# A change to a kernel

A Trainium2 kernel in raw Bass. Each change is traced through the code before it is run; then its result is given, and at the end why.

## The inputs

From the reference program:

~~~python
kernel_name = 'mk_xattn_ffn_d2_seqx_r4_99bfd0'
~~~

The reference program's inputs, by name, type and shape:

~~~text
x: float32 [8, 256, 256]
ctx_1024: float32 [8, 256, 256]
L0_xattn_in_proj_w: float32 [768, 256]
L0_xattn_in_proj_b: float32 [768]
L0_xattn_out_w: float32 [256, 256]
L0_xattn_out_b: float32 [256]
L0_ffn_router_w: float32 [16, 256]
L0_ffn_gate_up_w: float32 [16, 256, 512]
L0_ffn_down_w: float32 [16, 256, 256]
L0_ffn_shared_gate_w: float32 [512, 256]
L0_ffn_shared_up_w: float32 [512, 256]
L0_ffn_shared_down_w: float32 [256, 512]
L1_xattn_Wq: float32 [256, 256]
L1_xattn_bq: float32 [256]
L1_xattn_Wk: float32 [256, 256]
L1_xattn_bk: float32 [256]
L1_xattn_Wv: float32 [256, 256]
L1_xattn_bv: float32 [256]
L1_xattn_Wo: float32 [256, 256]
L1_xattn_bo: float32 [256]
L1_ffn_W_router: float32 [256, 8]
L1_ffn_b_router: float32 [8]
L1_ffn_W1: float32 [8, 256, 1024]
L1_ffn_b1: float32 [8, 1024]
L1_ffn_W2: float32 [8, 1024, 256]
L1_ffn_b2: float32 [8, 256]
~~~

## The kernel

This version passes the check below. Parts that the changes do not touch are left out, as marked.

~~~python
from contextlib import ExitStack
import concourse.bass as bass
from concourse import mybir
def xattn_moe_program(nc, a, out):
    F32, BF16, F16 = mybir.dt.float32, mybir.dt.bfloat16, mybir.dt.float16
    U32, I32 = mybir.dt.uint32, mybir.dt.int32
    ALU, ACT, AX = mybir.AluOpType, mybir.ActivationFunctionType, mybir.AxisListType
    ds = bass.ds
    P = 128
    N, D = a["x"].shape
    T = N // P
    KD = D // P
    TC = 4
    CW = TC * P
# ... lines 15 to 23 stand in the diff
    KV = [1, 2]
    NE = [16, 8]
    NS = [48, 39]
# ... lines 27 to 31 left out
    UPW = [512, 1024]
    HK = [2, 8]
# ... lines 34 to 38 left out
    WS = 64.0
# ... lines 40 to 44 left out
    with ctx:
        def sb(name, shape, dt=F32):
            return ctx.enter_context(nc.sbuf_tensor(name, shape, dt))
        def sem(name):
# ... lines 49 to 56 stand in the diff
        consts = sb("consts", list(a["consts"].shape))
        ident, ltri, ones = consts[:, 0:P], consts[:, P:2 * P], consts[:, 2 * P:3 * P]
        iota_e = consts[:, 3 * P:3 * P + 16]
# ... lines 60 to 84 stand in the diff
        hid = arena4[:, 1536:2560]
        gate_act = [arena4[:, 2048 + 256 * u:2304 + 256 * u] for u in range(2)]
# ... lines 87 to 100 left out
        staged1 = [place(1, FREE[1] - 1 - q % AHEAD) if q < AHEAD + 3 else (xn_buf, xnT_buf, arena4)[(q - AHEAD - 3) % 3][:, 0:PCOL[1]] for q in range(PIECES)]
# ... lines 102 to 109 stand in the diff
        stats = sb("stats", [P, TC, 6])
# ... lines 111 to 117 stand in the diff
        attT = sb("attT", [P, KD, P])
        logits = sb("logits", [P, T, 16])
        top = sb("top", [P, T, 8])
        top_i = sb("top_i", [P, T, 8], U32)
        idx_f = sb("idx_f", [P, 2, T, 1])
        hot1, hot2, hot, cnt, run0, run1 = (arena4[:, 2560 + 256 * i:2560 + 256 * (i + 1)] for i in range(6))
# ... lines 124 to 132 left out
        gates = sb("gates", [P, T, 2])
        gap = sb("gap", [P, T])
        bank = ctx.enter_context(nc.psum_tensor("bank", [P, 8, 512], F32))
        trT = bank[:, 0:2]
        kP, vP, qP = bank[:, 2:4], bank[:, 4:6], bank[:, 6:8]
        mx = [bank[:, 0], bank[:, 1]]
        sc = [bank[:, 2:4], bank[:, 4:6]]
        attP, misc = bank[:, 6], bank[:, 7]
        rP = [bank[:, 2], bank[:, 3]]
        posP, cntP = bank[:, 4], bank[:, 5]
        sgP, suP = [bank[:, 0], bank[:, 1]], [bank[:, 2], bank[:, 3]]
        sdP = bank[:, 6:8]
# ... lines 145 to 160 stand in the diff
            s["w_staged"] = [sem(f"w_staged{u}_{l}") for u in range(AHEAD + 1 if l else 3)]
            for n in ("rows_in", "y_stored") + (("b1_in", "b2_in") if l else ()):
                s[n] = [sem(f"{n}{u}_{l}") for u in range(2)]
            s["gathered"] = [sem(f"gathered{g}_{l}") for g in range(2)]
            return s
        B = [block_sems(l) for l in range(2)]
        sh = {n: sem(f"sh_{n}") for n in ("w_in", "xT_kept", "gu_mm", "act", "hid", "d_mm", "x")}
        class Steps:
            def __init__(self, eng, s, start=0):
                self.eng, self.sem, self.start, self.n = eng, s, start, 0
            def then(self, ins):
                self.n += 1
                ins.then_inc(self.sem, 1)
                self.eng.wait_ge(self.sem, self.start + self.n)
        def after(eng, s, count):
            if not (isinstance(count, int) and count <= 0):
                eng.wait_ge(s, count)
# ... lines 178 to 186 left out
        def in_all_pairs(eng, n, step):
            step(0, 0)
            step(1, 1)
            with eng.Fori(1, n // 2 - 1) as j:
                for u in range(2):
                    step(j * 2 + u, u)
            for i in range(n // 2 * 2 - 2, n):
# ... lines 194 to 231 stand in the diff
                    after(sp, s["v_mm"], c - 1)
                    sp.dma_start(ctxT[u], a["ctxT"].rearrange("(k p) t -> p k t", p=P)[:, :, ds(c * CW, CW)]).then_inc(s["ctx_in"][u], 16)
# ... lines 234 to 258 stand in the diff
                s = B[l]
                sp.wait_ge(s["x_att"], T)
                if l:
                    load_weights1(0, AHEAD)
                def step(c, u):
                    sp.wait_ge(s["xn_ready"], NC + c + 1)
                    sp.dma_start(xn_all[l][:, ds(c * TC, TC)].rearrange("p t d -> p (t d)"),
                                 xn[u].rearrange("p t d -> p (t d)")).then_inc(s["xn_kept"], 16)
                    if l == 0:
                        sp.wait_ge(s["xT_ready"], NC + c + 1)
                        sp.dma_start(xnT_all[:, :, ds(c * CW, CW)], xnT[u]).then_inc(sh["xT_kept"], 16)
                        if c == NC - 1:
                            sp.wait_ge(s["tr_mm"], 2 * NC)
                            sp.dma_start(sh_gate, a["sh_gate"].rearrange("(k p) n -> p k n", p=P)).then_inc(sh["w_in"], 16)
                            sp.wait_ge(s["r_mm"], c)
                            sp.dma_start(sh_down, a["sh_down"].rearrange("(k p) n -> p k n", p=P)).then_inc(sh["w_in"], 16)
                        sp.wait_ge(sh["xT_kept"], c * 16 + 16)
                    sp.wait_ge(s["xn_kept"], c * 16 + 16)
                    if l == 0 and c == NC - 1:
                        sp.dma_start(sh_up, a["sh_up"].rearrange("(k p) n -> p k n", p=P)).then_inc(sh["w_in"], 16)
# ... lines 279 to 302 left out
            def experts(l):
# ... lines 304 to 306 left out
                def step(i, u):
                    if l == 1:
                        e = sp.value_load(expert[0:1, ds(i, 1)], min_val=0, max_val=NE[l] - 1)
                        after(sp, s["hid_a"], (i - 1) * 2)
                        sp.dma_start(b1_col[u], a["exp_b1"][ds(e, 1)].rearrange("o p k -> p (o k)")).then_inc(s["b1_in"][u], 16)
                    if not (isinstance(i, int) and i < 2):
                        store_rows(i - 2, u)
                    if l == 1:
                        sp.dma_start(b2_row[u], a["exp_b2"][ds(e, 1)].to_broadcast([P, D])).then_inc(s["b2_in"][u], 16)
                def store_rows(i, u):
                    sp.wait_ge(s["y_ready"], i + 1)
                    sp.dma_start(slot_out[l][ds(i * P, P), :], y_rows[u]).then_inc(s["y_stored"][u], 16)
# ... lines 319 to 328 stand in the diff
                project(l)
                attend(l)
# ... lines 331 to 336 stand in the diff
            for g in range(GROUPS):
                sp.wait_ge(B[1]["x_ffn"], (g + 1) * T // GROUPS)
                of_group = slice(g * T // GROUPS, (g + 1) * T // GROUPS)
                sp.dma_start(out.rearrange("(t p) d -> p t d", p=P)[:, of_group], x_res[:, of_group]).then_inc(once["out_stored"], 16)
            sp.wait_ge(once["out_stored"], GROUPS * 16)
        @block.tensor
        def _(pe):
# ... lines 344 to 355 stand in the diff
                    last.then_inc(s["k_mm"], 1)
                    pe.wait_ge(s["xn_ready"], c + 1)
# ... lines 358 to 363 left out
                    for t in range(TC):
                        for k in range(KD):
                            last = mm(vP[:, t // 2, (t % 2) * D:(t % 2 + 1) * D], ctxT[u][:, k, t * P:(t + 1) * P], wv[:, k],
# ... lines 367 to 373 stand in the diff
                    last.then_inc(s["q_mm"], 1)
                in_chunks(step)
            def attend(l):
                s = B[l]
                KW = KV[l]
                NM = 4 * KW
                HM = H // NM
                NP = 2 * KW
# ... lines 382 to 395 stand in the diff
                    after(pe, s["x_att"], i - 2)
                    tr(misc[0:H, 0:P], neg_max[u][:], ident).then_inc(s["nmt_mm"], 1)
# ... lines 398 to 409 stand in the diff
                        after(pe, s["raw_ready"], i)
                    pe.wait_ge(s["exp_done"], i * NP + (half + 1) * KW)
# ... lines 412 to 436 left out
                def step(i, u):
# ... lines 438 to 453 left out
                    if left > 1:
# ... lines 455 to 463 stand in the diff
                maxima(1, 0, NM)
# ... lines 465 to 469 left out
            def route(l):
                s, E = B[l], NE[l]
# ... lines 472 to 478 left out
                def step(c, u):
                    if c + 1 < NC:
                        turn_tokens(c + 1, 1 - u)
                    pe.wait_ge(s["xT_ready"], NC + c + 1)
                    after(pe, s["lg_ready"], c - 1)
                    for t in range(TC):
                        for k in range(KD):
                            last = mm(rP[u][:, t * E:(t + 1) * E], xnT[u][:, k, t * P:(t + 1) * P], router_w[:, k, 0:E],
                                      start=k == 0, stop=k == KD - 1)
                    last.then_inc(s["r_mm"], 1)
                turn_tokens(0, 0)
                in_chunks(step)
            def dispatch(l):
# ... lines 492 to 498 stand in the diff
                    pe.wait_ge(sh["w_in"], 3 * 16)
                    pe.wait_ge(sh["xT_kept"], NC * 16)
                    pe.wait_ge(s["lg_ready"], NC)
                    pe.wait_ge(s["xT_ready"], 2 * NC)
# ... lines 503 to 517 left out
            def experts(l):
                s, S = B[l], NS[l]
                UB, KW = UPW[l] // P, HK[l]
# ... lines 521 to 626 left out
                e_last = experts_of(S - 1, 1)[0]
# ... lines 628 to 634 stand in the diff
                route(l)
# ... lines 636 to 643 left out
        def _(act):
            fn = nc.scalar.activation
            def project(l):
                s = B[l]
                def root(c):
                    act.wait_ge(s["var_ready"], c + 1)
# ... lines 650 to 669 stand in the diff
                s = B[l]
                KW = KV[l]
                NP = 2 * KW
                def step(i, u):
                    first = isinstance(i, int) and i == 0
                    for p in range(NP):
                        half = p // KW
                        act.wait_ge(s["sc_mm"], i * NP + p + 1)
                        if KW == 1:
                            after(act, s["pv_mm"], 2 * (i - 2) + half + 1)
                            dst = probs[2 * u + half]
# ... lines 681 to 687 stand in the diff
                    after(act, s["ott_mm"], i)
                    fn(att_raw[:], attP, ACT.Copy).then_inc(s["raw_ready"], 1)
                def copy_attention(i):
                    act.wait_ge(s["at_mm"], i + 1)
                    after(act, s["op_mm"], i)
# ... lines 693 to 703 stand in the diff
                def root(c):
                    act.wait_ge(s["var_ready"], NC + c + 1)
                    fn(std[:], var_eps[:], ACT.Sqrt).then_inc(s["sd_ready"], 1)
                def step(c, u):
                    if c + 1 < NC:
                        root(c + 1)
                    act.wait_ge(s["tr_mm"], NC + c + 1)
                    after(act, s["r_mm"], c - 1)
                    if l == 0:
                        after(act, sh["xT_kept"], (c - 1) * 16)
                    fn(xnT[u], trT, ACT.Copy).then_inc(s["xT_ready"], 1)
                    if l:
                        cut_all_high1(c, c + 1)
                if l:
                    act.wait_ge(s["x_att"], T)
                root(0)
                in_chunks(step)
            def make_gates(l):
# ... lines 722 to 730 stand in the diff
                    after(act, sh["hid"], c * SHB + m - 1)
                    fn(hid[:, (m % 2) * 512:(m % 2 + 1) * 512], sgP[m % 2], ACT.Silu).then_inc(sh["act"], 1)
# ... lines 733 to 759 left out
                def step(i, u):
                    if not (isinstance(i, int) and i + 2 >= S):
                        row_parts(0, i + 2, u)
                    if not (isinstance(i, int) and i + 1 >= S):
                        gate(i + 1, 1 - u)
# ... lines 765 to 772 left out
            def experts1():
                s, S = B[1], NS[1]
                def step(i, u):
                    if not (isinstance(i, int) and i + 2 >= S):
                        row_parts(1, i + 2, u)
                    if not (isinstance(i, int) and i + 1 >= S):
                        hidden(i + 1, 1 - u)
                def hidden(i, u):
                    act.wait_ge(s["b1_in"][u], (i // 2 + 1) * 16)
                    for half in range(2):
                        act.wait_ge(s["up_mm"], 2 * i + half + 1)
                        after(act, s["hidT_ready"], 4 * (i - 1) + 2 * half + 2)
                        for k in range(half * 4, half * 4 + 4):
                            last = fn(hid[:, k * P:(k + 1) * P], upP[u][:, half, (k % 4) * P:(k % 4 + 1) * P], ACT.Relu,
                                      bias=b1_col[u][:, k:k + 1], scale=1 / WS)
                        last.then_inc(s["hid_a"], 1)
                row_parts(1, 0, 0)
# ... lines 790 to 799 stand in the diff
                make_gates(l)
                if l == 0:
                    act.wait_ge(B[0]["x_att"], T)
# ... lines 803 to 808 left out
        def _(dve):
            v = nc.vector
            own = [Steps(dve, B[l]["step"]) for l in range(2)]
            def normalise(l, c, u, chain, n, free):
# ... lines 813 to 818 left out
                v.tensor_scalar(var_eps[:], mean_var[:, :, 1], EPS, None, ALU.add).then_inc(B[l]["var_ready"], 1)
# ... lines 820 to 822 left out
                for t in range(TC):
                    last = v.tensor_scalar(xn[u][:, t], x_res[:, ds(c * TC + t, 1)].rearrange("p o d -> p (o d)"),
                                           mean_var[:, t, 0:1], rstd[:, t:t + 1], ALU.subtract, ALU.mult)
# ... lines 826 to 846 stand in the diff
                                               vP[:, t // 2, (t % 2) * D:(t % 2 + 1) * D].rearrange("p (h d) -> p h d", h=H),
                                               bvo[:, 0].rearrange("p (h d) -> p h d", h=H), ALU.add)
# ... lines 849 to 860 stand in the diff
                KW = KV[l]
                NM = 4 * KW
                HM = H // NM
                def maxima(i, u, lo, hi):
# ... lines 865 to 876 stand in the diff
                    v.reciprocal(inv_den[:], sums[:, :, HD:V1]).then_inc(s["norm_step"], 1)
# ... lines 878 to 881 left out
                def add(i):
                    dve.wait_ge(s["op_mm"], i + 1)
                    x = x_res[:, ds(i, 1)].rearrange("p o d -> p (o d)")
                    v.tensor_tensor(x, misc[:, 0:D], x, ALU.add).then_inc(s["x_att"], 1)
                def step(i, u):
                    first, left = isinstance(i, int) and i == 0, T - 1 - i if isinstance(i, int) else T
                    if left > 0:
                        keep_maxima(i + 1)
                    if left > 1:
                        maxima(i + 2, u, 0, SPREAD[l][1])
                    if not first:
                        divide(i - 1)
                    if left > 1:
                        maxima(i + 2, u, SPREAD[l][1], SPREAD[l][2 * KW + 1])
                    if not first:
# ... lines 897 to 903 stand in the diff
                keep_maxima(0)
                maxima(1, 1, 0, NM)
                in_all_pairs(dve, T, step)
                divide(T - 1)
# ... lines 908 to 914 stand in the diff
                        after(dve, s["xn_kept"], (c - 1) * 16)
                    normalise(l, c, u, chain, NC + c, free)
                def step(c, u):
                    if c + 1 < NC:
                        prepare(c + 1, 1 - u)
                    if l:
                        cut_low(1, c)
                    dve.wait_ge(s["r_mm"], c + 1)
                    v.tensor_tensor(logits[:, ds(c * TC, TC), 0:E], rP[u][:, 0:TC * E].rearrange("p (t e) -> p t e", t=TC),
                                    router_b[:, 0:E].rearrange("p (o e) -> p o e", o=1).to_broadcast([P, TC, E]),
                                    ALU.add).then_inc(s["lg_ready"], 1)
                    dve.wait_ge(s["lg_ready"], c + 1)
                    for t in range(c * TC, (c + 1) * TC):
                        last = v.max(top[:, t], logits[:, t, 0:E])
                    chain.then(last)
                    for t in range(c * TC, (c + 1) * TC):
                        last = v.max_index(top_i[:, t], top[:, t], logits[:, t, 0:E])
                    chain.then(last)
# ... lines 933 to 935 left out
            def dispatch(l):
                s, E, S = B[l], NE[l], NS[l]
# ... lines 938 to 944 left out
                    v.tensor_copy(idx_f[:, 1], top_i[:, :, 1:2]).then_inc(s["routed"], 1)
                    dve.wait_ge(s["routed"], 1)
                else:
                    chain.then(v.tensor_copy(idx_f[:, 0], top_i[:, :, 0:1]))
                    chain.then(v.tensor_copy(idx_f[:, 1], top_i[:, :, 1:2]))
                    v.tensor_tensor(gap[:], top[:, :, 1], top[:, :, 0], ALU.subtract).then_inc(s["routed"], 1)
                v.tensor_tensor(h1, over_t(iota_e[:, 0:E]), idx_f[:, 0].to_broadcast([P, T, E]), ALU.is_equal)
                chain.then(v.tensor_tensor(h2, over_t(iota_e[:, 0:E]), idx_f[:, 1].to_broadcast([P, T, E]), ALU.is_equal))
# ... lines 953 to 959 stand in the diff
                    v.tensor_copy(dst[:, 0:d], src[:, 0:d])
                    chain.then(v.tensor_tensor(dst[:, d:T], src[:, d:T], src[:, 0:T - d], ALU.add))
                    src, dst = dst, (r1 if dst is r0 else r0)
# ... lines 963 to 966 left out
                src, dst = tiles_e, end0
                for d in STEPS(E):
                    v.tensor_copy(dst[:, 0:d], src[:, 0:d])
                    chain.then(v.tensor_tensor(dst[:, d:E], src[:, d:E], src[:, 0:E - d], ALU.add))
                    src, dst = dst, (end1 if dst is end0 else end0)
# ... lines 972 to 987 left out
                for i, h in enumerate((h1, h2)):
                    chain.then(v.tensor_tensor(cn, h, other, ALU.mult))
# ... lines 990 to 996 stand in the diff
                    chain.then(v.tensor_tensor(gates[:, :, 1], gates[:, :, 0], gap[:], ALU.mult))
# ... lines 998 to 1028 left out
                    v.tensor_scalar(y_rows[u], yP[u], 1 / (WS * HS[0]), None, ALU.mult).then_inc(s["y_ready"], 1)
# ... lines 1030 to 1052 left out
                def step(i, u):
                    if not (isinstance(i, int) and i + 2 >= S):
                        row_parts(l, i + 2, u)
                    if not (isinstance(i, int) and i < 1):
                        keep_result(l, i - 1, 1 - u)
                    if not (isinstance(i, int) and i + 1 >= S):
                        hidden(i + 1, 1 - u)
# ... lines 1060 to 1062 left out
                in_all_pairs(dve, S, step)
                keep_result(l, S - 1, (S - 1) % 2)
# ... lines 1065 to 1071 stand in the diff
                        last = v.scalar_tensor_tensor(out=x_res[:, t], in0=y_got[:, t, i], scalar=gates[:, t, i:i + 1],
                                                      in1=x_res[:, t], op0=ALU.mult, op1=ALU.add)
                        if i == 1:
                            last.then_inc(s["x_ffn"], 1)
# ... lines 1076 to 1082 stand in the diff
                route(l)
# ... lines 1084 to 1091 left out
            for g in range(GROUPS):
# ... lines 1093 to 1105 stand in the diff
                    pool.tensor_tensor(x, x, bvo[:, 1:2].to_broadcast([P, TC, D]), ALU.add).then_inc(s["bo_added"], 1)
                in_pairs(pool, NC, add_bias)
# ... lines 1108 to 1113 stand in the diff
                pool.wait_ge(s["xn_kept"], NC * 16)
                pool.wait_ge(s["routed"], 3)
# ... lines 1116 to 1121 left out
                def load_rows(i, u):
                    after(pool, s["xt_mm"], i - 1)
                    pool.dma_start(rows[u], slot_in[ds(i * P, P), :]).then_inc(s["rows_in"][u], 16)
                in_all_pairs(pool, NS[l], load_rows)
# ... lines 1126 to 1132 stand in the diff
                        for i in range(2):
# ... lines 1134 to 1175 left out
~~~

## The check

Each version is built for the chip and then run in the instruction-level simulator with its race detector on. The run must end, and the outputs must be finite and agree with the reference within bounds. A version can fail by a data race, a semaphore race, a deadlock, NaN or inf, wrong values, a read of memory that it has not written, or a refusal by the build. The simulator fills memory that was never written with NaN and refuses most reads of bytes that still belong to an earlier tile.

## Change 1, to the kernel above

~~~diff
--- before.py
+++ after.py
@@ -15,9 +15,12 @@
     NC = T // TC
     H, HD = 16, 16
     HB = P // HD
-    PARTS = 3
-    QK = [(0, 0), (0, 1), (1, 0), (1, 1), (0, 2), (2, 0)]
+    PARTS = 2
+    QK = [(0, 0), (0, 1), (1, 0)]
     KR = len(QK) * HD
+    AS = 16.0
+    SHIFT = 32768.0
+    STACKS = 2 * len(QK)
     SCALE = float(HD) ** -0.5
     EPS = 1e-5
     V1 = HD + 1
@@ -49,8 +52,6 @@
             return ctx.enter_context(nc.semaphore(name))
         def dram(name, shape, dt):
             return nc.dram_tensor(name, shape, dt, kind="Internal").ap()
-        q_parts_d = [dram(f"q_parts_d{l}", (NC, P, PARTS, KD, CW), BF16) for l in range(2)]
-        k_parts_d = [dram(f"k_parts_d{l}", (NC, P, PARTS, KD, CW), BF16) for l in range(2)]
         slot_in = dram("slot_in", (NS[0] * P, D), F32)
         slot_out = [dram(f"slot_out{l}", (NS[l] * P, D), F32) for l in range(2)]
         x_res = sb("x_res", [P, T, D])
@@ -60,25 +61,21 @@
         iota_c = consts[:, 3 * P + 16:3 * P + 32]
         iota_s = consts[:, 3 * P + 32:3 * P + 32 + 48]
         arena = sb("arena", [P, 38656])
-        k_stack = arena[:, 0:16384].bitcast(BF16).rearrange("p (h t) -> p h t", h=H)
-        q_stack = arena[:, 16384:24576].bitcast(BF16).rearrange("p (h t) -> p h t", h=H)
+        k_stack, q_stack = (arena[:, w:w + 8192].bitcast(F16).rearrange("p (h t) -> p h t", h=H // 2) for w in (0, 8192))
+        k_parts, q_parts = ([arena[:, w + 1024 * u:w + 1024 * (u + 1)].bitcast(F16).rearrange("p (s m t) -> p s m t", s=PARTS, m=KD)
+                             for u in range(2)] for w in (16384, 18432))
         arena2, arena3, arena4 = arena[:, 24576:28672], arena[:, 28672:33024], arena[:, 33024:38656]
         wts_bytes = arena[:, :].bitcast(mybir.dt.uint8)
         wts = [arena[:, 0:PIECES * PCOL[l]].bitcast(F16).rearrange("p (q c) -> p q c", c=PCOL[l]) for l in range(2)]
         keep_at = [20480, 28672]
         xn_all = [arena[:, w:w + T * D].rearrange("p (t d) -> p t d", t=T) for w in keep_at]
         FREE = [keep_at[l] // PCOL[l] for l in range(2)]
-        y_got = arena[:, 16384:16384 + 2 * T * D].rearrange("p (t s d) -> p t s d", t=T, s=2)
-        qf = arena2[:, 0:1024].rearrange("p (m t) -> p m t", m=KD)
-        kf = arena2[:, 1024:2048].rearrange("p (m t) -> p m t", m=KD)
-        rest = arena2[:, 2048:3072].rearrange("p (m t) -> p m t", m=KD)
+        y_got = arena[:, 20480:20480 + 2 * T * D].rearrange("p (t s d) -> p t s d", t=T, s=2)
         probs = [arena2[:, 1024 * i:1024 * (i + 1)] for i in range(4)]
         sh_hid = [arena2[:, 2048 * u:2048 * (u + 1)].rearrange("p (m t) -> p m t", m=SHB) for u in range(2)]
         v_all = arena3[:, 0:T * H * V1].rearrange("p (t h c) -> p t h c", t=T, h=H)
         xnT_all = arena3[:, 0:KD * N].rearrange("p (k t) -> p k t", k=KD)
         ctxT = [arena4[:, 1024 * u:1024 * (u + 1)].rearrange("p (k t) -> p k t", k=KD) for u in range(2)]
-        q_parts = arena4[:, 2048:3584].bitcast(BF16).rearrange("p (s m t) -> p s m t", s=PARTS, m=KD)
-        k_parts = arena4[:, 3584:5120].bitcast(BF16).rearrange("p (s m t) -> p s m t", s=PARTS, m=KD)
         rows = [arena4[:, 256 * u:256 * (u + 1)] for u in range(2)]
         rowsT = [[arena4[:, 512 + 128 * (2 * u + part):640 + 128 * (2 * u + part)].bitcast(F16).rearrange("p (k t) -> p k t", k=KD)
                   for part in range(2)] for u in range(2)]
@@ -102,8 +99,11 @@
         staged = [staged0, staged1]
         stager = [q - AHEAD if AHEAD <= q < AHEAD + 3 else q - 3 if q >= AHEAD + 6 else -1 for q in range(PIECES)]
         att_w = sb("att_w", [P, 4, KD, D])
-        wq, wk, wv, wo = (att_w[:, i] for i in range(4))
-        bqk = sb("bqk", [P, 2, KD])
+        wv, wo = att_w[:, 2], att_w[:, 3]
+        wqk = arena4[:, 2048:3072].rearrange("p (w k d) -> p w k d", w=2, k=KD)
+        wq, wk = wqk[:, 0], wqk[:, 1]
+        bqk_raw, bqk = sb("bqk_raw", [P, 2, KD]), sb("bqk", [P, 2, KD])
+        far = arena4[0:16, 3072:3584].bitcast(F16)
         bvo = sb("bvo", [P, 2, D])
         router_w = sb("router_w", [P, KD, 16])
         router_b = sb("router_b", [P, 16])
@@ -111,7 +111,7 @@
         mean_var = sb("mean_var", [P, TC, 2])
         var_eps, std, rstd = (sb(n, [P, TC]) for n in ("var_eps", "std", "rstd"))
         neg_max = [sb(f"neg_max{u}", [P, H]) for u in range(2)]
-        neg_maxT = sb("neg_maxT", [H, P], BF16)
+        neg_maxT = sb("neg_maxT", [H, P], F16)
         att_raw = sb("att_raw", [P, 512])
         inv_den = sb("inv_den", [P, H, 1])
         att = sb("att", [P, D])
@@ -145,16 +145,18 @@
         upP = [bank[:, 2 * u:2 * u + 2] for u in range(2)]
         yP = [bank[:, 4 + u, 0:D] for u in range(2)]
         rowsTP = [bank[:, 6 + u, 0:D] for u in range(2)]
-        once = {n: sem(n) for n in ("inputs_in", "zeros_set", "slots_zeroed", "out_stored")}
+        once = {n: sem(n) for n in ("consts_in", "zeros_set", "ones_set", "far_set", "far_in", "w_in", "wqk_ready", "gates_ready", "cnt_mm", "slots_zeroed", "out_stored")}
+        x_in = [sem(f"x_in{c}") for c in range(min(NC, 2))]
         def block_sems(l):
-            names = """w_in var_ready sd_ready xn_ready bo_added k_mm v_mm tr_mm q_mm kf_ready xT_ready qf_ready
-                kparts_ready qparts_ready v_ready ones_set k_stored q_stored k_in q_in chunk_step
+            names = """var_ready sd_ready xn_ready bo_added k_mm v_mm tr_mm q_mm k_hi xT_ready q_hi
+                kparts_ready qparts_ready v_ready chunk_step
                 max_mm max_read nmt_mm nm_ready shift_in sc_mm exp_done pv_mm raw_ready ott_mm norm_step
                 norm_done at_mm atT_ready op_mm x_att
                 r_mm lg_ready xn_kept
-                step routed cnt_mm gates_ready scattered
+                step routed scattered
                 w_hi w_lo xt_mm rows_hi rowsT_ready up_mm hid_a hidT_ready dn_mm y_ready x_ffn""".split()
             s = {n: sem(f"{n}_{l}") for n in names}
+            s["k_in"], s["q_in"] = ([sem(f"{n}_in{u}_{l}") for u in range(2)] for n in "kq")
             s["ctx_in"] = [sem(f"ctx_in{u}_{l}") for u in range(2)]
             if l == 0:
                 s["hid_v"] = sem("hid_v_0")
@@ -194,38 +196,39 @@
                 step(i, i % 2)
         def least(x, top):
             return min(x, top) if isinstance(x, int) else x
-        def stack(queue, dst, parts_d, c, which, column, s_in):
-            src = parts_d[ds(c, 1)].rearrange("o (h r) s m t -> r (o s m) h t", r=HD)
-            for b, pair in enumerate(QK):
-                for m in range(KD):
-                    queue.dma_start(dst[HD * b:HD * (b + 1), HB * m:HB * (m + 1), ds(column, CW)],
-                                    src[:, pair[which] * KD + m]).then_inc(s_in, 16)
-        def load_queries(queue, l, c):
+        def group_rows(h, n):
+            g = h % 8 // 4
+            return slice(64 * g, 64 * g + n)
+        def at(h):
+            return h % 4 * 2 + h // 8
+        def column(h):
+            return h % 8 // 4 * 8 + at(h)
+        def stack(queue, dst, parts, c, which, s_in):
+            for g in range(2):
+                for b, pair in enumerate(QK):
+                    queue.dma_start(dst[64 * g + HD * b:64 * g + HD * (b + 1), :, ds(c * CW, CW)],
+                                    parts[64 * g:64 * g + 64, pair[which]]).then_inc(s_in, 16)
+        def stacked(eng, s_in, c):
+            for u in range(2):
+                if c >= u:
+                    eng.wait_ge(s_in[u], ((c - u) // 2 + 1) * STACKS * 16)
+        W_IN = 8 * 16
+        def load_attention_weights(queue, l):
             s = B[l]
-            if c >= 2:
-                queue.wait_ge(s["sc_mm"], (c - 1) * TC * 2 * KV[l])
-            after(queue, s["q_in"], c * len(QK) * KD * 16)
-            queue.wait_ge(s["q_stored"], c * 16 + 16)
-            stack(queue, q_stack, q_parts_d[l], c, 0, (c % 2) * CW, s["q_in"])
+            w = a[f"att_w{l}"].rearrange("(q p) n -> p q n", p=P)
+            queue.dma_start(att_w[:, 0:2].rearrange("p w k n -> p (w k) n"), w[:, 0:2 * KD]).then_inc(once["w_in"], 16)
+            for g in range(2):
+                queue.dma_start(bqk_raw[64 * g:64 * g + 64].rearrange("p b m -> p (b m)"),
+                                a[f"bqk{l}"][64 * g:64 * g + 64].rearrange("(s r) c -> r s c", s=4)).then_inc(once["w_in"], 16)
+            queue.dma_start(att_w[:, 2:4].rearrange("p w k n -> p (w k) n"), w[:, 2 * KD:4 * KD]).then_inc(once["w_in"], 16)
+            for i in range(2):
+                queue.dma_start(bvo[:, i], a[f"bvo{l}"][i:i + 1, :].to_broadcast([P, D])).then_inc(once["w_in"], 16)
+            queue.dma_start(router_w[:, :, 0:NE[l]],
+                            a[f"router_w{l}"].rearrange("(k p) e -> p k e", p=P)).then_inc(once["w_in"], 16)
+            queue.dma_start(router_b[:, 0:NE[l]], a[f"router_b{l}"].to_broadcast([P, NE[l]])).then_inc(once["w_in"], 16)
         block = ctx.enter_context(nc.Block())
         @block.sync
         def _(sp):
-            def load_attention_weights(l):
-                s = B[l]
-                if l:
-                    sp.wait_ge(B[0]["x_att"], T)
-                    sp.wait_ge(B[0]["lg_ready"], NC)
-                sp.dma_start(att_w[:].rearrange("p w k n -> p (w k) n"),
-                             a[f"att_w{l}"].rearrange("(q p) n -> p q n", p=P)).then_inc(s["w_in"], 16)
-                sp.dma_start(bqk[:].rearrange("p b m -> p (b m)"), a[f"bqk{l}"]).then_inc(s["w_in"], 16)
-                for i in range(2):
-                    sp.dma_start(bvo[:, i], a[f"bvo{l}"][i:i + 1, :].to_broadcast([P, D])).then_inc(s["w_in"], 16)
-                sp.dma_start(router_w[:, :, 0:NE[l]],
-                             a[f"router_w{l}"].rearrange("(k p) e -> p k e", p=P)).then_inc(s["w_in"], 16)
-                sp.dma_start(router_b[:, 0:NE[l]], a[f"router_b{l}"].to_broadcast([P, NE[l]])).then_inc(s["w_in"], 16)
-            def store_parts(parts_d, c, parts, s_stored):
-                sp.dma_start(parts_d[ds(c, 1)].rearrange("o p s m t -> p (o s m t)"),
-                             parts.rearrange("p s m t -> p (s m t)")).then_inc(s_stored, 16)
             def project(l):
                 s = B[l]
                 def load_context(c, u):
@@ -234,25 +237,25 @@
                 def step(c, u):
                     if c + 1 < NC:
                         load_context(c + 1, 1 - u)
-                    else:
-                        if l:
-                            sp.wait_ge(B[0]["x_ffn"], T)
-                        load_queries(sp, l, 0)
                     sp.wait_ge(s["kparts_ready"], c + 1)
-                    store_parts(k_parts_d[l], c, k_parts, s["k_stored"])
-                    sp.wait_ge(s["k_stored"], c * 16 + 16)
-                    sp.wait_ge(s["k_in"], (c * len(QK) * KD + 1) * 16)
-                    stack(sp, k_stack, k_parts_d[l], c, 1, c * CW, s["k_in"])
+                    stack(sp, k_stack, k_parts[u], c, 1, s["k_in"][u])
                     sp.wait_ge(s["qparts_ready"], c + 1)
-                    store_parts(q_parts_d[l], c, q_parts, s["q_stored"])
+                    stack(sp, q_stack, q_parts[u], c, 0, s["q_in"][u])
                 load_context(0, 0)
-                sp.dma_start(k_stack[KR:KR + 1].rearrange("o h t -> o (h t)"), a["ones_row"].bitcast(BF16)).then_inc(s["k_in"], 16)
+                if l == 0:
+                    for c in range(1, NC):
+                        load_x(c)
+                sp.wait_ge(once["far_set"], l + 1)
+                for g in range(2):
+                    sp.dma_start(k_stack[64 * g + KR:64 * g + KR + 1].rearrange("o h t -> o (h t)"), far).then_inc(once["far_in"], 16)
                 in_chunks(step)
             def attend(l):
                 s = B[l]
                 def place_shift(i):
                     sp.wait_ge(s["nm_ready"], i + 1)
-                    sp.dma_start(q_stack[KR:KR + 1, :, ds((i % (2 * TC)) * P, P)], neg_maxT[:]).then_inc(s["shift_in"], 16)
+                    for g in range(2):
+                        sp.dma_start(q_stack[64 * g + KR:64 * g + KR + 1, :, ds(i * P, P)],
+                                     neg_maxT[8 * g:8 * g + 8]).then_inc(s["shift_in"], 16)
                 for i in range(T):
                     place_shift(i)
             def route(l):
@@ -319,10 +322,12 @@
                 in_all_pairs(sp, S, step)
                 for i in range(S - 2, S):
                     store_rows(i, i % 2)
-            sp.dma_start(x_res[:], a["x"].rearrange("(t p) d -> p t d", p=P)).then_inc(once["inputs_in"], 16)
-            sp.dma_start(consts[:], a["consts"]).then_inc(once["inputs_in"], 16)
+            def load_x(c):
+                of_chunk = slice(c * TC, (c + 1) * TC)
+                sp.dma_start(x_res[:, of_chunk], a["x"].rearrange("(t p) d -> p t d", p=P)[:, of_chunk]).then_inc(x_in[min(c, 1)], 16)
+            load_x(0)
+            sp.dma_start(consts[:], a["consts"]).then_inc(once["consts_in"], 16)
             for l in range(2):
-                load_attention_weights(l)
                 if l:
                     for u in range(2):
                         sp.wait_ge(B[0]["y_stored"][u], NS[0] // 2 * 16)
@@ -331,6 +336,7 @@
                 route(l)
                 if l == 0:
                     load_weights0()
+                    load_attention_weights(sp, 1)
                 else:
                     load_weights1(AHEAD, PIECES)
                 experts(l)
@@ -344,12 +350,12 @@
             mm, tr = nc.tensor.matmul, nc.tensor.transpose
             def project(l):
                 s = B[l]
-                pe.wait_ge(s["w_in"], 6 * 16)
+                pe.wait_ge(once["wqk_ready"], (l + 1) * 2)
                 if l:
                     pe.wait_ge(B[0]["y_ready"], NS[0])
                 def step(c, u):
                     pe.wait_ge(s["ctx_in"][u], (c // 2 + 1) * 16)
-                    after(pe, s["kf_ready"], c)
+                    after(pe, s["kparts_ready"], c)
                     for m in range(KD):
                         for k in range(KD):
                             last = mm(kP[:, m], wk[:, k, m * P:(m + 1) * P], ctxT[u][:, k], start=k == 0, stop=k == KD - 1)
@@ -367,7 +373,7 @@
                                       start=k == 0, stop=k == KD - 1)
                     last.then_inc(s["v_mm"], 1)
                     pe.wait_ge(s["xT_ready"], c + 1)
-                    after(pe, s["qf_ready"], c)
+                    after(pe, s["qparts_ready"], c)
                     for m in range(KD):
                         for k in range(KD):
                             last = mm(qP[:, m], wq[:, k, m * P:(m + 1) * P], xnT[u][:, k], start=k == 0, stop=k == KD - 1)
@@ -382,14 +388,14 @@
                 keys = lambda i: i * P if KW == 1 else (i // 2) * (2 * P)
                 def maxima(i, lo, hi):
                     if lo == 0:
-                        pe.wait_ge(s["k_in"], ((i // TC + 1) * len(QK) * KD + 1) * 16)
-                        pe.wait_ge(s["q_in"], (i // TC + 1) * len(QK) * KD * 16)
+                        stacked(pe, s["k_in"], i // TC)
+                        stacked(pe, s["q_in"], i // TC)
                     for m in range(lo, hi):
                         after(pe, s["max_read"], i * NM + m - 1)
                         for hh in range(HM):
                             h = m * HM + hh
-                            last = mm(mx[m % 2][:, hh * KW * P:(hh + 1) * KW * P], q_stack[0:KR, h, ds((i % (2 * TC)) * P, P)],
-                                      k_stack[0:KR, h, ds(keys(i), KW * P)], start=True, stop=True)
+                            last = mm(mx[m % 2][:, hh * KW * P:(hh + 1) * KW * P], q_stack[group_rows(h, KR), at(h), ds(i * P, P)],
+                                      k_stack[group_rows(h, KR), at(h), ds(keys(i), KW * P)], start=True, stop=True)
                         last.then_inc(s["max_mm"], 1)
                 def turn_maxima(i, u):
                     pe.wait_ge(s["max_read"], (i + 1) * NM)
@@ -398,12 +404,14 @@
                 def scores(i, p):
                     half, kv = p // KW, p % KW
                     if p == 0:
-                        pe.wait_ge(s["shift_in"], (i + 1) * 16)
+                        if i == 0:
+                            pe.wait_ge(once["far_in"], (l + 1) * 2 * 16)
+                        pe.wait_ge(s["shift_in"], (i + 1) * 2 * 16)
                     after(pe, s["exp_done"], i * NP + p - 1)
-                    for hh in range(8):
+                    for hh in (0, 4, 1, 5, 2, 6, 3, 7):
                         h = half * 8 + hh
-                        last = mm(sc[p % 2][:, hh // 4, (hh % 4) * P:(hh % 4 + 1) * P], k_stack[0:KR + 1, h, ds(keys(i) + kv * P, P)],
-                                  q_stack[0:KR + 1, h, ds((i % (2 * TC)) * P, P)], start=True, stop=True)
+                        last = mm(sc[p % 2][:, hh // 4, (hh % 4) * P:(hh % 4 + 1) * P], k_stack[group_rows(h, KR + 1), at(h), ds(keys(i) + kv * P, P)],
+                                  q_stack[group_rows(h, KR + 1), at(h), ds(i * P, P)], start=True, stop=True)
                     last.then_inc(s["sc_mm"], 1)
                 def values(i, u, half):
                     if half == 0:
@@ -455,9 +463,9 @@
                         maxima(i + 2, SPREAD[l][NP + 1], NM)
                     values(i, u, 1)
                 pe.wait_ge(s["xT_ready"], NC)
-                pe.wait_ge(s["kf_ready"], NC)
+                pe.wait_ge(s["kparts_ready"], NC)
                 pe.wait_ge(s["v_ready"], NC)
-                pe.wait_ge(s["qf_ready"], NC)
+                pe.wait_ge(s["qparts_ready"], NC)
                 pe.wait_ge(s["v_ready"], NC + 1)
                 maxima(0, 0, NM)
                 turn_maxima(0, 0)
@@ -492,7 +500,7 @@
                 s, E = B[l], NE[l]
                 pe.wait_ge(s["routed"], 2)
                 mm(posP[:, 0:T * E], ltri, hot[:, 0:T * E], start=True, stop=True)
-                mm(cntP[:, 0:T * E], ones, hot[:, 0:T * E], start=True, stop=True).then_inc(s["cnt_mm"], 1)
+                mm(cntP[:, 0:T * E], ones, hot[:, 0:T * E], start=True, stop=True).then_inc(once["cnt_mm"], 1)
             def shared(c, u):
                 s = B[0]
                 if c == 0:
@@ -628,7 +636,7 @@
                 may_finish(S - 1)
                 for n in range(n_second):
                     second_product(e_last, (S - 1) % 2, n)
-            pe.wait_ge(once["inputs_in"], 32)
+            pe.wait_ge(once["consts_in"], 16)
             for l in range(2):
                 project(l)
                 attend(l)
@@ -650,20 +658,27 @@
                     fn(std[:], var_eps[:], ACT.Sqrt).then_inc(s["sd_ready"], 1)
                 def step(c, u):
                     act.wait_ge(s["k_mm"], c + 1)
-                    after(act, s["kparts_ready"], c)
+                    after(act, s["k_in"][u], c // 2 * STACKS * 16)
                     for m in range(KD):
-                        last = fn(kf[:, m], kP[:, m], ACT.Identity, bias=bqk[:, 1, m:m + 1])
-                    last.then_inc(s["kf_ready"], 1)
+                        last = fn(k_parts[u][:, 0, m], kP[:, m], ACT.Identity, bias=bqk[:, 1, m:m + 1])
+                    last.then_inc(s["k_hi"], 1)
                     act.wait_ge(s["tr_mm"], c + 1)
                     after(act, s["q_mm"], c - 1)
                     fn(xnT[u], trT, ACT.Copy).then_inc(s["xT_ready"], 1)
                     if c + 1 < NC:
                         root(c + 1)
                     act.wait_ge(s["q_mm"], c + 1)
-                    after(act, s["qparts_ready"], c)
+                    after(act, s["q_in"][u], c // 2 * STACKS * 16)
                     for m in range(KD):
-                        last = fn(qf[:, m], qP[:, m], ACT.Identity, bias=bqk[:, 0, m:m + 1])
-                    last.then_inc(s["qf_ready"], 1)
+                        last = fn(q_parts[u][:, 0, m], qP[:, m], ACT.Identity, bias=bqk[:, 0, m:m + 1])
+                    last.then_inc(s["q_hi"], 1)
+                act.wait_ge(once["w_in"], (l + 1) * W_IN)
+                if l:
+                    act.wait_ge(B[0]["y_ready"], NS[0])
+                fn(wqk.rearrange("p w k (a r s) -> p (w k a) r s", r=HD, s=4),
+                   att_w[:, 0:2].rearrange("p w k (a s r) -> p (w k a) r s", s=4, r=HD), ACT.Copy, scale=AS).then_inc(once["wqk_ready"], 1)
+                fn(bqk[:].rearrange("p b m -> p (b m)"), bqk_raw[:].rearrange("p b m -> p (b m)"), ACT.Copy, scale=AS).then_inc(once["wqk_ready"], 1)
+                act.wait_ge(once["wqk_ready"], (l + 1) * 2)
                 root(0)
                 in_chunks(step)
             def attend(l):
@@ -681,7 +696,7 @@
                         else:
                             after(act, s["pv_mm"], 2 * (i - 1) + half + 1)
                             dst = probs[p]
-                        fn(dst.rearrange("p (b w) -> p b w", b=2), sc[p % 2], ACT.Exp, scale=SCALE).then_inc(s["exp_done"], 1)
+                        fn(dst.rearrange("p (b w) -> p b w", b=2), sc[p % 2], ACT.Exp, scale=SCALE / AS ** 2).then_inc(s["exp_done"], 1)
                         if p == max(NP - 2, 1) and not first:
                             copy_attention(i - 1)
                     act.wait_ge(s["pv_mm"], 2 * (i + 1))
@@ -693,11 +708,7 @@
                     fn(attT[:].rearrange("p k t -> p (k t)"), misc[:, 0:D], ACT.Copy).then_inc(s["atT_ready"], 1)
                 act.wait_ge(s["kparts_ready"], NC)
                 act.wait_ge(s["qparts_ready"], NC)
-                load_queries(act, l, 1)
-                for i in range(T):
-                    step(i, i % 2)
-                    if i % TC == TC - 1 and i // TC + 2 < NC:
-                        load_queries(act, l, i // TC + 2)
+                in_all_pairs(act, T, step)
                 copy_attention(T - 1)
             def route(l):
                 s = B[l]
@@ -722,9 +733,9 @@
                 s = B[l]
                 act.wait_ge(s["routed"], 1)
                 if l == 0:
-                    fn(gates[:], top[:, :, 0:2], ACT.Sigmoid).then_inc(s["gates_ready"], 1)
+                    fn(gates[:], top[:, :, 0:2], ACT.Sigmoid).then_inc(once["gates_ready"], 1)
                 else:
-                    fn(gap[:], gap[:], ACT.Exp).then_inc(s["gates_ready"], 1)
+                    fn(gap[:], gap[:], ACT.Exp).then_inc(once["gates_ready"], 1)
             def shared(c, u):
                 for m in range(SHB):
                     act.wait_ge(sh["gu_mm"], (c * SHB + m) * 2 + 1)
@@ -790,10 +801,8 @@
                 row_parts(1, 1, 1)
                 hidden(0, 0)
                 in_all_pairs(act, S, step)
-            act.wait_ge(B[0]["w_in"], 6 * 16)
+            load_attention_weights(act, 0)
             for l in range(2):
-                if l:
-                    act.wait_ge(B[1]["w_in"], 6 * 16)
                 project(l)
                 attend(l)
                 route(l)
@@ -826,21 +835,22 @@
                 last.then_inc(B[l]["xn_ready"], 1)
             def project(l):
                 s = B[l]
-                def cut(f, parts, chain, s_ready):
-                    chain.then(v.tensor_copy(parts[:, 0], f))
-                    chain.then(v.tensor_tensor(rest, f, parts[:, 0], ALU.subtract))
-                    chain.then(v.tensor_copy(parts[:, 1], rest))
-                    v.tensor_tensor(parts[:, 2], rest, parts[:, 1], ALU.subtract).then_inc(s_ready, 1)
+                def cut_rest(parts, f, bias, s_ready):
+                    for m in range(KD):
+                        last = v.scalar_tensor_tensor(out=parts[:, 1, m], in0=f[:, m], scalar=bias[:, m:m + 1], in1=parts[:, 0, m],
+                                                      op0=ALU.add, op1=ALU.subtract)
+                    last.then_inc(s_ready, 1)
                 chain = Steps(dve, s["chunk_step"])
                 def prepare(c, u):
                     if l:
                         combine(0, c)
+                    else:
+                        dve.wait_ge(x_in[min(c, 1)], 16 if c == 0 else (NC - 1) * 16)
                     normalise(l, c, u, chain, c,
                               lambda: after(dve, s["tr_mm"], c - 1))
                 def step(c, u):
-                    dve.wait_ge(s["kf_ready"], c + 1)
-                    after(dve, s["k_stored"], c * 16)
-                    cut(kf, k_parts, chain, s["kparts_ready"])
+                    dve.wait_ge(s["k_hi"], c + 1)
+                    cut_rest(k_parts[u], kP, bqk[:, 1], s["kparts_ready"])
                     dve.wait_ge(s["v_mm"], c + 1)
                     for t in range(TC):
                         last = v.tensor_tensor(v_all[:, ds(c * TC + t, 1), :, 0:HD].rearrange("p o h d -> p (o h) d"),
@@ -849,12 +859,11 @@
                     last.then_inc(s["v_ready"], 1)
                     if c + 1 < NC:
                         prepare(c + 1, 1 - u)
-                    dve.wait_ge(s["qf_ready"], c + 1)
-                    after(dve, s["q_stored"], c * 16)
-                    cut(qf, q_parts, chain, s["qparts_ready"])
+                    dve.wait_ge(s["q_hi"], c + 1)
+                    cut_rest(q_parts[u], qP, bqk[:, 0], s["qparts_ready"])
                 prepare(0, 0)
-                dve.wait_ge(s["w_in"], 6 * 16)
-                dve.wait_ge(s["ones_set"], 1)
+                dve.wait_ge(once["w_in"], (l + 1) * W_IN)
+                dve.wait_ge(once["ones_set"], l + 1)
                 in_chunks(step)
             def attend(l):
                 s = B[l]
@@ -865,12 +874,12 @@
                     after(dve, s["nmt_mm"], i - 1)
                     for m in range(lo, hi):
                         dve.wait_ge(s["max_mm"], i * NM + m + 1)
-                        v.tensor_reduce(neg_max[u][:, m * HM:(m + 1) * HM], mx[m % 2].rearrange("p (h k) -> p h k", h=HM),
+                        v.tensor_reduce(neg_max[u][:, column(m * HM):column(m * HM) + 2 * HM - 1:2], mx[m % 2].rearrange("p (h k) -> p h k", h=HM),
                                         AX.X, ALU.max, negate=True).then_inc(s["max_read"], 1)
                 def keep_maxima(i):
                     dve.wait_ge(s["nmt_mm"], i + 1)
-                    after(dve, s["shift_in"], i * 16)
-                    v.tensor_copy(neg_maxT[:], misc[0:H, 0:P]).then_inc(s["nm_ready"], 1)
+                    after(dve, s["shift_in"], i * 2 * 16)
+                    v.tensor_scalar(neg_maxT[:], misc[0:H, 0:P], 1 / SHIFT, None, ALU.mult).then_inc(s["nm_ready"], 1)
                 def divide(i):
                     dve.wait_ge(s["ott_mm"], i + 1)
                     sums = misc.rearrange("p (h c) -> p h c", c=32)
@@ -897,7 +906,7 @@
                         add(i - 1)
                     if left > 1:
                         maxima(i + 2, u, SPREAD[l][2 * KW + 1], NM)
-                dve.wait_ge(s["qf_ready"], NC)
+                dve.wait_ge(s["qparts_ready"], NC)
                 v.memset(attP, 0.0).then_inc(s["v_ready"], 1)
                 dve.wait_ge(s["bo_added"], NC)
                 maxima(0, 0, 0, NM)
@@ -908,7 +917,7 @@
                 add(T - 1)
             def route(l):
                 s, E = B[l], NE[l]
-                chain = Steps(dve, s["chunk_step"], NC * 9)
+                chain = Steps(dve, s["chunk_step"], NC * 3)
                 def prepare(c, u):
                     def free():
                         dve.wait_ge(s["tr_mm"], NC + c - 1)
@@ -953,7 +962,7 @@
                 v.tensor_tensor(ha, h1, h2, ALU.add).then_inc(s["routed"], 1)
                 if l == 0:
                     shared(0, 0)
-                dve.wait_ge(s["cnt_mm"], 1)
+                dve.wait_ge(once["cnt_mm"], l + 1)
                 chain.then(v.tensor_copy(cn, cntP[:, 0:T * E].rearrange("p (t e) -> p t e", t=T)))
                 src, dst = cn, r0
                 for d in STEPS(T):
@@ -990,7 +999,7 @@
                     chain.then(v.reduce_sum(slot_f[:, i], cn, axis=AX.X))
                 v.tensor_copy(slot[:], slot_f[:]).then_inc(s["routed"], 1)
                 if l == 1:
-                    dve.wait_ge(s["gates_ready"], 1)
+                    dve.wait_ge(once["gates_ready"], l + 1)
                     dve.wait_ge(s["routed"], 3)
                     chain.then(v.tensor_scalar(slot_f[:, 0], gap[:], 1.0, None, ALU.add))
                     chain.then(v.reciprocal(gates[:, :, 0], slot_f[:, 0]))
@@ -1065,7 +1074,7 @@
             def combine(l, g):
                 s = B[l]
                 chain = own[l]
-                dve.wait_ge(s["gates_ready"], 1)
+                dve.wait_ge(once["gates_ready"], l + 1)
                 dve.wait_ge(s["gathered"][g % 2], (g // 2 + 1) * 2 * T // GROUPS * 16)
                 for i in range(2):
                     for t in range(g * T // GROUPS, (g + 1) * T // GROUPS):
@@ -1076,7 +1085,7 @@
                     if i == 0:
                         chain.then(last)
                 dve.wait_ge(s["x_ffn"], (g + 1) * T // GROUPS)
-            dve.wait_ge(once["inputs_in"], 32)
+            dve.wait_ge(once["consts_in"], 16)
             for l in range(2):
                 project(l)
                 attend(l)
@@ -1093,13 +1102,14 @@
                 combine(1, g)
         @block.gpsimd
         def _(pool):
+            pool.memset(far, SHIFT).then_inc(once["far_set"], 1)
             pool.memset(zeros, 0.0).then_inc(once["zeros_set"], 1)
             for l in range(2):
                 s = B[l]
                 if l == 0:
                     pool.wait_ge(once["zeros_set"], 1)
-                    pool.memset(v_all, 1.0).then_inc(s["ones_set"], 1)
-                pool.wait_ge(s["w_in"], 6 * 16)
+                    pool.memset(v_all, 1.0).then_inc(once["ones_set"], 1)
+                pool.wait_ge(once["w_in"], (l + 1) * W_IN)
                 def add_bias(c, u):
                     pool.wait_ge(s["xn_ready"], c + 1)
                     x = x_res[:, ds(c * TC, TC)]
@@ -1108,6 +1118,7 @@
                 if l == 0:
                     n = NS[0] // T
                     for i in range(T):
+                        pool.wait_ge(s["x_att"], i + 1)
                         pool.dma_start(slot_in[ds(i * n * P, n * P), :].rearrange("(p r) d -> p r d", p=P),
                                        zeros.rearrange("p (o w) -> p o w", o=1).to_broadcast([P, n, D])).then_inc(once["slots_zeroed"], 16)
                 pool.wait_ge(once["slots_zeroed"], T * 16)
@@ -1126,7 +1137,8 @@
                 for u in range(2):
                     pool.wait_ge(s["y_stored"][u], (NS[l] + 1 - u) // 2 * 16)
                 if l == 0:
-                    pool.memset(v_all, 1.0).then_inc(B[1]["ones_set"], 1)
+                    pool.memset(far, SHIFT).then_inc(once["far_set"], 1)
+                    pool.memset(v_all, 1.0).then_inc(once["ones_set"], 1)
                 for g in range(GROUPS):
                     after(pool, s["gathered"][g % 2], g // 2 * 2 * T // GROUPS * 16)
                     for t in range(g * T // GROUPS, (g + 1) * T // GROUPS):
~~~

### Trace

1. Hunks in order.
 - Constants: PARTS 2, QK three pairs, KR 48, AS 16, SHIFT 32768, STACKS 6.
 - DRAM part buffers go. k_stack, q_stack become F16 [P,8,2048] at arena words 0 and 8192; k_parts and q_parts are pairs at 16384 and 18432; y_got moves to 20480; qf, kf, rest go.
 - wq, wk become views of wqk (arena4 2048:3072); far is arena4[0:16, 3072:3584]; bqk_raw is new; neg_maxT is F16.
 - Semaphores: once gains consts_in, ones_set, far_set, far_in, w_in, wqk_ready, gates_ready, cnt_mm; x_in is new; k_in, q_in become pairs.
 - Helpers group_rows, at, column, stack, stacked, load_attention_weights.
 - SP: direct stacking, far rows, split shift, chunked x, layer 1 weights earlier.
 - PE: new operands and waits. ACT: hi parts, wqk, bqk, exp scale, looped attend.
 - DVE: cut_rest, strided neg_max, scaled neg_maxT, chain base NC*3. Pool: far memsets, zeroing paced by x_att.

2. Sizes. The old k_stack held 32768 BF16 over 16 heads, so N=2048, T=16, NC=4; wqk's slice gives KD=2, D=256. The new stacks hold 16384 F16 = 8*2048. One parts buffer is 1024 words = 2048 F16 = 2*2*512. The parts end at 20480, exactly where y_got begins; y_got is 8192 words and ends at 28672, before arena3. far holds 16*1024 = 16384 F16, the length of one k_stack row. These agree.

3. Does the head permutation agree everywhere? Original column a*64+s*16+r is head 4a+s. ACT puts it at a*64+r*4+s, so m=a//2 and partition 64*(a%2)+4r+s. The stack DMA source is [64,2,512], walked as r,s,m,t; the destination is [16,8,512], walked as r,(2s+m),t. `at(h)` = h%4*2+h//8 = 2s+m, and group_rows gives a%2. Head 13: a=3, s=1, group 1, at=3; both sides give 3. The bias DMA walks "(s r) c -> r s c" into partition 4r+s, the same order. Unequal shapes of equal count already occur in the neg_maxT DMA of the passing kernel ([1,16,128] from [16,128]), so this form is accepted there.

4. Maxima columns. Layer 0, KW=1, HM=4, m=3: column(12)=9, slice 9:16:2, four columns 9,11,13,15; heads 12 to 15 map to those. Layer 1, HM=2, m=7: column(14)=8+4+1=13, slice 13:16:2 gives 13 and 15. After the transpose, neg_maxT[8g:8g+8] is ordered by at(h), matching the eight slots of the row. Closed.

5. Arithmetic. Weights and bias are both multiplied by 16, scores by 256, and Exp uses SCALE/AS**2. The shift is 32768 * (negated max/32768). 32768 fits F16. Rounding of the shift is common to all keys of a query and divides out. hi plus lo gives about 22 bits; the dropped (1,1) product is about 2^-22 relative. cut_rest computes (kP+bias)-hi with one PSUM input, and the scalar is an fp32 [P,1].

6. PE row tiles. Operands now start at partition 0 or 64, K 48 or 49. The Trainium skill's PSUM page warns that different row tiles may not write one bank at once. Scores use order 0,4,1,5,..., bank index hh//4, and the group is also hh//4: each row tile has its own bank. Layer 0 maxima: bank m%2, group m%2. Layer 1: m=0 (group 0) and m=2 (group 1) share bank 0, but `after(pe, s["max_read"], i * NM + m - 1)` requires m=0 to have been read. Closed.

7. Parts reuse. Chunk 2 rewrites k_parts[0] after `after(act, s["k_in"][u], c // 2 * STACKS * 16)` = 96, all six DMAs of chunk 0. The DVE lo write follows k_hi, hence the same wait. q_in is alike. Can increments of chunk 2 meet the wait for 96? They are issued after kparts_ready 3, which follows that wait, so no. PE needs k_in[0]≥96 for chunk 0; for chunk 3, k_in[0]≥192 and k_in[1]≥192. Totals match.

8. PSUM between ACT and DVE: DVE reads kP after k_hi, put on the second ACT instruction. PE rewrites kP after kparts_ready c, which implies both readers are done. qP is alike.

9. Far rows: memset, far_set 1, two DMAs, far_in 32, and PE waits for 32 before the first score; maxima read only 48 rows. Layer 1: the memset follows all y_stored, far_set 2, far_in 64. The dispatch buffers at 3072:3584 were last used before y_ready. shift_in: two DMAs per i, PE waits (i+1)*32, and DVE waits i*32 before overwriting neg_maxT.

10. Weights. load_attention_weights has 1+2+1+2+1+1 = 8 DMAs, W_IN=128. PE gets wv through ACT's w_in wait and wqk_ready. Layer 1 wqk overlays gate and dispatch areas; ACT waits `B[0]["y_ready"], NS[0]`. The old explicit x_att and lg_ready waits are gone. SP's route waits x_att T, covering att_w, bvo and bqk_raw. For router_w it prints only r_mm≥3, for router_b nothing direct. load_weights0, which comes between, is left out; whether it closes chunk 3 is not visible, so no fault can be asserted. It remains a doubt.

11. x arrival: x_in[0] 16, x_in[1] three DMAs, waited at 48. Chunk chain: normalise keeps three of the former nine steps, six belonged to cut, so NC*3 is right. cnt_mm and gates_ready are waited at l+1. Pool zeroing waits x_att i+1, while its biases, which DVE needs, were issued before: no cycle.

12. y_got now covers arena2. The layer 0 gathers follow all y_stored; sh_hid readers in the shared product precede them only if shared work finishes before the last y_ready, and that placement is left out. In layer 1, probs writes follow qparts_ready NC, after every combine(0,c) on DVE. Closed for probs.

13. `if c >= u` in stacked: if PE's attend is looped, c is an expression. The first looped call is i=2, maxima(4), so c=1 and both waits are proper; the comparison must merely be accepted as true. The driving call is left out. ACT's step under in_all_pairs tests `isinstance(i, int)`, and its waits already accept expressions. Semaphores: eight per-block names go and four slots come, twice, minus 8; once +7, x_in +2: a net of one more. The printed total is 149+AHEAD, and the Trainium skill gives 256; AHEAD is not shown.

14. Weighing: no certain fault. The remaining doubts, in order, are the hidden wait before router_w and router_b are reloaded, the symbolic comparison, and sh_hid under y_got. The riskiest new access is the two row tiles writing score banks, closed by `sc[p % 2][:, hh // 4` with group equal to hh//4. The forecast is a pass.

Verdict before the run: it passes the check (chance of passing: 77 in 100).

### Result

The version passed the check. It also gave the right result on a Trainium2 chip.

## Why change 1 passed

A near version failed with a data race:

~~~text
RaceCondition: Single-core race (core 0)
WRITE(bank) without proper synchronization with prior op READ(bank) which is DVE instruction #87, but this WRITE is only synchronized with DVE instructions through #80.
Prior Instruction I-9192 : DVE TensorScalarPtr wait:S[q_hi_0]>=4 out=[dt.float16@arena_set+39936:[[77312, 128], [1, 512]]] in=[dt.float32@bank_set+3072:[[4096, 128], [1, 512]], dt.float32@bqk_set:[[4, 128], [1, 1]], dt.float16@arena_set+38912:[[77312, 128], [1, 512]]] op0=AluOpType.add reverse0=False op1=AluOpType.subtract reverse1=False apply_transpose=False is_tensor_scalar_addr=False is_scalar_tensor_tensor=True is_tensor_tensor_scan=False negate_second_output=False 
[cut]
~~~

From that version to this one:

~~~diff
--- before.py
+++ after.py
@@ -907,5 +907,5 @@
                     if left > 1:
                         maxima(i + 2, u, SPREAD[l][2 * KW + 1], NM)
-                dve.wait_ge(s["q_hi"], NC)
+                dve.wait_ge(s["qparts_ready"], NC)
                 v.memset(attP, 0.0).then_inc(s["v_ready"], 1)
                 dve.wait_ge(s["bo_added"], NC)
~~~

The easy place to break is bank 6, on DVE. `qP` is `bank[:, 6:8]` and `attP` is `bank[:, 6]`. Before the change only ACT read `qP`, writing `qf`, so waiting on `qf_ready` before `v.memset(attP, 0.0)` covered every reader. Now `cut_rest(q_parts[u], qP, ...)` makes DVE a second reader, after `q_hi`. ACT's signal no longer says that all readers are done. This version waits on `qparts_ready` for NC, which the last `scalar_tensor_tensor` of `cut_rest` increments, so both reads of chunk 3 are complete before the memset.

The near version waited on `q_hi`. Its message shows the read: wait `q_hi_0` >= 4, `bank_set+3072`, which is 6*512, the start of bank 6, with output at fp16 offset 39936 = 36864 + 2048 + 1024, the low part of `q_parts[1]`, m=0. The write is synchronised with DVE only through #80, the read is #87. The writing instruction is cut from the message; it is likely the memset, since only its wait differs and PE waits on `qparts_ready` itself. If it is the memset, the message shows that the checker does not count DVE program order as completion of a DVE read. The near version on a chip: not run.

The trace in hindsight. The forecast was right. Step 8 came nearest: it found DVE reading `kP` and `qP` after ACT, but tested only PE as the next writer and never `v.memset(attP, 0.0)` over bank 6, where the near version failed. Step 14 named the row tiles as the riskiest access instead. The pass settles step 10's doubt on `router_w` and `router_b`, step 12's on `sh_hid` under `y_got`, and step 13's on the symbolic comparison and the semaphore total, as far as the check goes; those rested on left-out lines. The chip result was right too.

To carry over. When a change makes a second engine read a PSUM bank, recheck every later write to that bank, including one on the new reader's own engine, and make it wait for the last reader's completion instead of the first reader's.
